# A change to a kernel

A Trainium2 kernel in Tile for eight cores. Each change is traced through the code before it is run; then its result is given, and at the end why.

## The inputs

From the reference program:

~~~python
kernel_name = 'mk_decoder_postln_d1_seqx_r8_51a411'
~~~

The reference program's inputs, by name, type and shape, before any split over the cores:

~~~text
x: bfloat16 [4, 256, 256]
ctx_512: bfloat16 [4, 256, 64]
L0_attn_Wq: bfloat16 [256, 256]
L0_attn_Wk: bfloat16 [256, 64]
L0_attn_Wv: bfloat16 [256, 64]
L0_attn_Wo: bfloat16 [256, 256]
L0_xattn_W0: bfloat16 [8, 64, 32]
L0_xattn_a_self0: bfloat16 [8, 32]
L0_xattn_a_neigh0: bfloat16 [8, 32]
L0_xattn_b0: bfloat16 [8, 32]
L0_xattn_W1: bfloat16 [8, 256, 32]
L0_xattn_a_self1: bfloat16 [8, 32]
L0_xattn_a_neigh1: bfloat16 [8, 32]
L0_xattn_b1: bfloat16 [8, 32]
L0_ffn_gate_w: bfloat16 [256, 8]
L0_ffn_gate_b: bfloat16 [8]
L0_ffn_w1: bfloat16 [8, 256, 1024]
L0_ffn_b1: bfloat16 [8, 1024]
L0_ffn_w2: bfloat16 [8, 1024, 256]
L0_ffn_b2: bfloat16 [8, 256]
~~~

## The kernel

This version passes the check below. Parts that the changes do not touch are left out, as marked.

~~~python
import numpy as np
import concourse.bass as bass
from concourse import mybir
from concourse.kernels.custom_comms.operand import DstId, remote_transfer
from concourse.libnrt import PhysicalAddress, get_dma_mask_from_physical, logical_to_physical_core_id
BF = mybir.dt.bfloat16
F32 = mybir.dt.float32
F32R = mybir.dt.float32r
U32 = mybir.dt.uint32
I32 = mybir.dt.int32
ACT = mybir.ActivationFunctionType
ALU = mybir.AluOpType
AX = mybir.AxisListType
ENG = mybir.EngineType
G8 = [list(range(8))]
ISQ = float(1.0 / np.sqrt(np.float32(8.0)))
def input_shard_spec():
    return {
        "x": (("core_a", "core_b"), None, None),
        "ctx_512": (("core_a", "core_b"), None, None),
    }
def _tables():
# ... lines 23 to 36 left out
    causal, bias = [], []
# ... lines 38 to 45 left out
def _route(arm, rank, sender=None):
    def phys_of(r):
        return logical_to_physical_core_id(arm.logical - arm.logical % 8 + r, arm.node_id_4, trn_type="TRN2")
    phys = phys_of(rank)
    mask = get_dma_mask_from_physical(arm.pa.phys if sender is None else phys_of(sender), phys)
    pa = PhysicalAddress.from_phys(phys)
    return DstId(rid=pa.rid, pnc=pa.pnc), [e for e in range(16) if mask >> e & 1]
def _mask(engines):
    return sum(1 << e for e in engines)
def kernel(tc, ins, outs):
# ... lines 56 to 62 left out
    sel_t = nc.inline_tensor(sel_np, name="tab_sel")
    with (
        tc.tile_pool(name="sb", bufs=1) as sb,
        tc.tile_pool(name="wk", bufs=3) as wk,
        tc.tile_pool(name="ps_sc", bufs=4, space=bass.MemoryType.PSUM) as ps_sc,
        tc.tile_pool(name="ps_mm", bufs=2, space=bass.MemoryType.PSUM) as ps_mm,
        tc.tile_pool(name="ps_pv", bufs=2, space=bass.MemoryType.PSUM) as ps_pv,
        tc.manual_schedule(),
    ):
        def sct(name):
            return ps_sc.tile([128, 512], F32, name=name, tag="sc")
        def mmt(name):
            return ps_mm.tile([128, 512], F32, name=name, tag="mm")
        def pvt(name):
            return ps_pv.tile([128, 512], F32, name=name, tag="pv")
        wz = sb.tile([128, 512], BF, name="wz")
        nc.vector.memset(wz[:], 0.0)
        identf = sb.tile([128, 128], F32, name="identf")
        nc.gpsimd.memset(identf[:], 0.0)
        nc.gpsimd.affine_select(out=identf[:], in_=identf[:], compare_op=ALU.not_equal, fill=1.0, base=0, pattern=[[-1, 128]], channel_multiplier=1)
        ident = sb.tile([128, 128], BF, name="ident")
        nc.gpsimd.tensor_copy(ident[:], identf[:])
        def busy(dst, n):
            for _ in range(n):
                nc.tensor.matmul(dst[:], lhsT=wz[:, 0:128], rhs=wz[:], start=True, stop=True)
        busy(pvt("warm"), 7)
        x_sb = sb.tile([128, 2, 256], BF, name="x_sb")
        nc.sync.dma_start(out=x_sb[:], in_=ins["x"][0].rearrange("(t p) d -> p t d", p=128))
        wkk = sb.tile([128, 2, 64], BF, name="wkk")
        nc.scalar.dma_start(out=wkk[:], in_=ins["L0_attn_Wk"].rearrange("(k p) n -> p k n", p=128))
        wq = sb.tile([128, 2, 256], BF, name="wq")
        nc.scalar.dma_start(out=wq[:], in_=ins["L0_attn_Wq"].rearrange("(k p) n -> p k n", p=128))
        rope = sb.tile([128, 2, 256], F32, name="rope")
        nc.sync.dma_start(out=rope[:], in_=rope_t[:, :].rearrange("p (s n) -> p s n", s=2))
        misc = sb.tile([128, misc_np.shape[1]], F32, name="misc")
# ... lines 98 to 103 left out
        wv = sb.tile([128, 2, 64], BF, name="wv")
# ... lines 105 to 110 left out
        cmask = sb.tile([128, 64], F32, name="cmask")
        nc.sync.dma_start(out=cmask[:], in_=causal_t[bass.ds(sp_par, 1), :, :].rearrange("a p f -> (a p) f"))
        ctx = sb.tile([128, 2, 64], BF, name="ctx")
        ctx_src = ins["ctx_512"][0].rearrange("(i two) d -> i two d", two=2)
        nc.sync.dma_start(out=ctx[:, 0, :], in_=ctx_src[:, bass.ds(sp_par, 1), :])
        nc.sync.dma_start(out=ctx[:, 1, :], in_=ctx_src[:, bass.ds(sp_opar, 1), :])
        w0 = sb.tile([64, 8, 32], BF, name="w0")
        nc.sync.dma_start(out=w0[:], in_=ins["L0_xattn_W0"].rearrange("h f o -> f h o"))
        def bload(key, rows, n, eng=nc.sync):
            t = sb.tile([rows, n], BF, name="bc_" + key)
            ap = ins[key][:]
            if len(ins[key].shape) == 2:
                ap = ap.rearrange("h o -> (h o)")
            eng.dma_start(out=t[:], in_=ap.rearrange("(a n) -> a n", a=1).broadcast_to([rows, n]))
            return t
        as0 = bload("L0_xattn_a_self0", 64, 256)
        an0 = bload("L0_xattn_a_neigh0", 64, 256)
        b0r = bload("L0_xattn_b0", 1, 256, nc.gpsimd)
        selr = sb.tile([8, 8, 128], F32R, name="selr")
        nc.gpsimd.dma_start(out=selr[:].bitcast(F32), in_=sel_t[:, :].rearrange("k (h n) -> k h n", h=8))
        fw1 = sb.tile([128, 8, 2, 1024], BF, name="fw1")
        fw2 = sb.tile([128, 8, 8, 256], BF, name="fw2")
        def wload(e):
            nc.sync.dma_start(out=fw1[:, e], in_=ins["L0_ffn_w1"][e].rearrange("(k p) f -> p k f", p=128))
            nc.sync.dma_start(out=fw2[:, e], in_=ins["L0_ffn_w2"][e].rearrange("(b p) d -> p b d", p=128))
        wload(0)
        wo = sb.tile([64, 4, 256], BF, name="wo")
# ... lines 138 to 140 left out
        xq = sb.tile([128, 256], BF, name="xq")
        nc.sync.dma_start(out=xq[:], in_=ins["x"][0].rearrange("(i two) d -> i two d", two=2)[:, bass.ds(sp_par, 1), :])
        w1g = sb.tile([128, 2, 8, 32], BF, name="w1g")
        for k in range(2):
            nc.sync.dma_start(out=w1g[:, k], in_=ins["L0_xattn_W1"][:, 128 * k:128 * k + 128, :].rearrange("h f o -> f h o"))
        cbias = sb.tile([128, 256], F32, name="cbias")
        nc.sync.dma_start(out=cbias[:], in_=bias_t[bass.ds(sp_par, 1), :, :].rearrange("a p f -> (a p) f"))
        as1 = bload("L0_xattn_a_self1", 128, 256)
        an1 = bload("L0_xattn_a_neigh1", 128, 256)
        b1r = bload("L0_xattn_b1", 1, 256)
        for e in range(1, 5):
            wload(e)
        gb = bload("L0_ffn_gate_b", 128, 8)
        gw = sb.tile([128, 2, 8], BF, name="gw")
        nc.sync.dma_start(out=gw[:], in_=ins["L0_ffn_gate_w"].rearrange("(k p) e -> p k e", p=128))
        fb1 = sb.tile([64, 128], BF, name="fb1")
        nc.sync.dma_start(out=fb1[:], in_=ins["L0_ffn_b1"].rearrange("e (b p) -> (e b) p", p=128))
        fb2 = sb.tile([8, 256], BF, name="fb2")
        nc.sync.dma_start(out=fb2[:], in_=ins["L0_ffn_b2"][:, :])
        nc.scalar.preload_act_table_set("natural_log_exp_and_others")
        vpad = sb.tile([128, 2, 8 * 144], F32R, name="vpad", tag="vpad")
        nc.gpsimd.memset(vpad[:].bitcast(F32), 0.0)
        vdiag = vpad[:].rearrange("p b (g c) -> p b g c", c=144)
        nc.gpsimd.memset(vdiag[:, :, :, 64:72].bitcast(F32), 1.0)
        eps_t = sb.tile([128, 1], F32, name="eps_t")
        nc.gpsimd.memset(eps_t[:], 1e-5)
        ones_r = sb.tile([1, 128], BF, name="ones_r")
        nc.gpsimd.memset(ones_r[:], 1.0)
        ones_c = sb.tile([128, 1], F32, name="ones_c")
        nc.gpsimd.memset(ones_c[:], 1.0)
        identp = sb.tile([128, 128], F32R, name="identp")
        nc.gpsimd.tensor_scalar(identp[:], identf[:], 0.8, None, op0=ALU.mult)
        identn = sb.tile([128, 128], F32R, name="identn")
        nc.gpsimd.tensor_scalar(identn[:], identf[:], -0.8, None, op0=ALU.mult)
        wkr = sb.tile([128, 2, 2, 256], BF, name="wkr")
        wk_src = wkk[:].rearrange("p k (g d) -> p (k g) d", g=8)[:, :, None, :].broadcast_to([128, 16, 4, 8])
        wk_src2 = wkk[:].rearrange("p k (g n two) -> p (k g) n two", g=8, two=2)
        nc.vector.tensor_copy(wkr[:, 0].rearrange("p k (g r d) -> p (k g) r d", g=8, r=4), wk_src)
        wk_dst = wkr[:, 1].rearrange("p k (g r n two) -> p (k g) r n two", g=8, r=4, two=2)
        for i in range(2):
            nc.vector.tensor_copy(wk_dst[:, :, :, :, i], wk_src2[:, :, None, :, 1 - i].broadcast_to([128, 16, 4, 4]))
        wqs = sb.tile([128, 2, 256], BF, name="wqs")
        wq_p = wq[:].rearrange("p k (n two) -> p (k n) two", two=2)
        wqs_p = wqs[:].rearrange("p k (n two) -> p (k n) two", two=2)
        for i in range(2):
            nc.scalar.copy(wqs_p[:, :, i], wq_p[:, :, 1 - i])
        xT = sb.tile([128, 2, 256], BF, name="xT")
        for k in range(2):
            tp = ps_mm.tile([128, 256], BF, name="tp", tag="mm")
            for t in range(2):
                nc.tensor.transpose(tp[:, 128 * t:128 * t + 128], x_sb[:, t, 128 * k:128 * k + 128], ident[:])
            nc.vector.tensor_copy(xT[:, k, :], tp[:])
        xTo = xT[:].rearrange("p k (i two) -> p k two i", two=2)
        rope_own = rope[:].rearrange("p s (i two) -> p s two i", two=2)
        kT = sb.tile([128, 2, 256], F32R, name="kT")
        qr = sb.tile([128, 2, 128], F32, name="qr")
        qbd = sb.tile([128, 2, 4, 128], F32R, name="qbd", tag="qbd")
        kps, qps = [], []
        def proj(b):
            kp = mmt("kp") if b == 0 else pvt("kp")
            qp = mmt("qp") if b == 0 else pvt("qp")
            kps.append(kp)
            qps.append(qp)
            for i in range(2):
                for k in range(2):
                    nc.tensor.matmul(kp[:, 256 * i:256 * i + 256], lhsT=wkr[:, i, k, 128 * b:128 * b + 128], rhs=xT[:, k, :], start=(k == 0), stop=(k == 1))
            for i, w in ((0, wq), (1, wqs)):
                for k in range(2):
                    nc.tensor.matmul(qp[:, 128 * i:128 * i + 128], lhsT=w[:, k, 128 * b:128 * b + 128], rhs=xTo[:, k, bass.ds(pe_par, 1), :], start=(k == 0), stop=(k == 1))
        def rotate(b):
            kt = wk.tile([128, 2, 256], F32, name="kt", bufs=2)
            nc.vector.tensor_tensor(kt[:].rearrange("p s n -> p (s n)"), kps[b][:], rope[:].rearrange("p s n -> p (s n)"), op=ALU.mult)
            nc.gpsimd.tensor_tensor(kT[:, b, :], kt[:, 0, :], kt[:, 1, :], op=ALU.add)
            qt = wk.tile([128, 2, 128], F32, name="qt", bufs=2)
# ... lines 215 to 231 left out
        def qk(b, t, gi):
            sc = sct("sc")
            rows = slice(32 * gi, 32 * gi + 32)
            if t == 0:
                nc.tensor.matmul(sc[:], lhsT=kT[rows, b, 0:128], rhs=qbd[rows, b].rearrange("p j q -> p (j q)"), start=True, stop=True, tile_position=(32 * gi, 0))
            else:
                nc.tensor.matmul(sc[:, 0:256].rearrange("p (j q) -> p j q", j=4), lhsT=kT[rows, b, 128:256], rhs=qbd[rows, b, :, 64:128], start=True, stop=True, tile_position=(32 * gi, 0))
            return sc
        def expo(t, sc):
            w = 128 if t == 0 else 64
            pt = wk.tile([128, 4, w], F32R, name=f"pt{t}", tag=f"pt{t}", bufs=6)
            nc.scalar.activation(pt[:], sc[:, 0:4 * w].rearrange("p (j q) -> p j q", j=4), ACT.Exp, scale=ISQ)
            return pt
        def mask(pt, eng=nc.vector):
            eng.tensor_tensor(pt[:, :, 0:64], pt[:, :, 0:64].bitcast(F32), cm4, op=ALU.mult)
        def pv_acc(b, t, gi, pt):
            g = 4 * b + gi
            lhs = vpad[:, t, 136 * g:136 * g + 128]
            lo = pvs[0][:, 0:256].rearrange("p (j q) -> p j q", j=4)
            hi = pvs[1][:, 0:256].rearrange("p (j q) -> p j q", j=4)
            if t == 0:
                nc.tensor.matmul(lo, lhsT=lhs, rhs=pt[:, :, 0:64], start=(g == 0), stop=(g == 7))
                nc.tensor.matmul(hi, lhsT=lhs, rhs=pt[:, :, 64:128], start=(g == 0), stop=False)
            else:
                nc.tensor.matmul(hi, lhsT=lhs, rhs=pt[:], start=False, stop=(g == 7))
        oT = sb.tile([64, 4, 128], F32R, name="oT")
        def normalise(half):
            src = pvs[half]
            yield
            lns = wk.tile([64, 256], F32, name="lns", tag="pt1", bufs=6)
            nc.scalar.activation(lns[:], src[64:128, 0:256], ACT.Ln)
            rs = wk.tile([64, 256], F32, name="rs", tag="pt1", bufs=6)
            nc.scalar.activation(rs[:], lns[:], ACT.Exp, scale=-1.0)
            yield
            nc.vector.tensor_tensor(oT[:, :, 64 * half:64 * half + 64], src[0:64, 0:256].rearrange("p (j q) -> p j q", j=4), rs[:].rearrange("p (j q) -> p j q", j=4), op=ALU.mult)
        ctp = ps_mm.tile([64, 2, 128], BF, name="ctp", tag="mm")
# ... lines 268 to 278 left out
        tmp0 = sb.tile([64, 2, 8, 32], F32, name="tmp0")
        for i, a in enumerate((as0, an0)):
            nc.gpsimd.tensor_tensor(tmp0[:, i], w0[:], a[:].rearrange("p (h o) -> p h o", h=8), op=ALU.mult)
        def fold(dst, src, n, part):
            w = 16
            while w:
                d = dst if w == 1 else src[:, :, 0:w]
                nc.gpsimd.tensor_tensor(d, src[:, :, 0:w], src[:, :, w:2 * w], op=ALU.add)
                w //= 2
        wsn0 = sb.tile([64, 16, 1], F32R, name="wsn0")
        fold(wsn0[:], tmp0[:].rearrange("p s h o -> p (s h) o"), 16, 64)
        wor = sb.tile([64, 4, 256], F32R, name="wor")
        for i in range(4):
            mask(pts[i])
        cT = sb.tile([64, 2, 128], BF, name="cT")
        cTr = sb.tile([64, 2, 128], F32R, name="cTr")
        kmx = sb.tile([128, 2], F32, name="kmx")
        qmx = sb.tile([128, 2], F32, name="qmx")
        okf = sb.tile([128, 2], F32, name="okf")
        oki = sb.tile([1, 1], I32, name="oki")
        def bound(stage):
# ... lines 300 to 307 left out
            else:
                okp = mmt("okp")
                nc.tensor.matmul(okp[0:1, 0:2], lhsT=ones_c[:], rhs=okf[:], start=True, stop=True)
                nc.vector.tensor_reduce(oki[:], okp[0:1, 0:2], axis=AX.X, op=ALU.min)
        norm0, norm1 = normalise(0), normalise(1)
        for i in range(4, 22, 2):
# ... lines 314 to 322 left out
            if i < 16:
                for k in pair:
                    mask(pts[k], nc.gpsimd if tiles[k][1] and tiles[k][2] == 1 else nc.vector)
            if i == 4:
                nc.vector.tensor_copy(cT[:], ctp[:])
                nc.gpsimd.tensor_copy(cTr[:], cT[:])
            if i == 6:
                bound(0)
# ... lines 331 to 336 left out
        next(norm0, None)
        stp = mmt("stp")
        nc.tensor.matmul(stp[0:8, 0:256], lhsT=wsn0[:, 8:16, 0], rhs=cTr[:].rearrange("p r n -> p (r n)"), start=True, stop=True)
        nc.tensor.matmul(stp[:, 256:264], lhsT=cTr[:, 0, :], rhs=wsn0[:, 0:8, 0], start=True, stop=True)
        s0 = sb.tile([128, 2, 8], F32, name="s0")
        t0 = sb.tile([8, 256], F32R, name="t0")
        nc.vector.tensor_copy(t0[:], stp[0:8, 0:256])
        nc.vector.tensor_copy(s0[:, 0], stp[:, 256:264])
        nc.vector.tensor_scalar(s0[:, 1], stp[:, 256:264], -1.0, None, op0=ALU.mult)
        nc.gpsimd.tensor_copy(wor[:], wo[:])
        def spread(banks, r, t, order=(0, 1, 2, 3)):
            w = 256 if r is None else 128
            for h in [2 * b + i for b in order for i in range(2)]:
                c = 256 * (h % 2) + 128 * (r or 0)
                nc.tensor.matmul(banks[h // 2][:, c:c + w], lhsT=selr[:, h, :], rhs=t, start=(h % 2 == 0 and not r), stop=False, skip_group_check=True)
        def bend(h, banks, sv, A, act, c0=0, c1=256):
            src = banks[h // 2][:, 256 * (h % 2) + c0:256 * (h % 2) + c1]
            if act:
                nc.scalar.activation(A[:, h, c0:c1], src, ACT.Relu, bias=sv[:, 1, h:h + 1], scale=-1.0)
            else:
                nc.vector.tensor_scalar(A[:, h, c0:c1], src, sv[:, 0, h:h + 1], 0.0, op0=ALU.add, op1=ALU.min)
        def addback(h, banks, A, act):
            dst = banks[h // 2][:, 256 * (h % 2):256 * (h % 2) + 256]
            nc.tensor.matmul(dst, lhsT=(identp if act else identn)[:], rhs=A[:, h, :], start=False, stop=True, skip_group_check=True)
        next(norm1, None)
        okv = nc.values_load(oki[0:1, 0:1], engines=[ENG.PE, ENG.Activation, ENG.DVE], min_val=0, max_val=128)
        banks0 = [sct("tb") for _ in range(4)]
        spread(banks0, None, t0[:], (0, 1))
        A0 = sb.tile([128, 8, 256], F32R, name="A0", tag="A")
        bend(2, banks0, s0, A0, False)
        for h in range(2):
            bend(h, banks0, s0, A0, True)
        w1r = sb.tile([128, 2, 272], F32R, name="w1r")
        nc.gpsimd.tensor_copy(w1r[:, :, 0:256], w1g[:].rearrange("p k h o -> p k (h o)"))
        wide = tc.alloc_semaphore("wide")
        with tc.If(okv < 128):
            fs = [wk.tile([128, 2, 256], F32, name="fs", tag="pt0", bufs=6) for _ in range(2)]
            ft = fs[0][:].rearrange("p a n -> p (a n)").rearrange("p (j q) -> p j q", j=4)
            sel32 = [wk.tile([32, 4, 128], F32R, name="sel32", tag="pt0", bufs=6) for _ in range(2)]
            mx = sb.tile([128, 32], F32, name="mx")
            mbd = wk.tile([32, 4, 128], F32R, name="mbd", tag="pt0", bufs=6)
            fe = wk.tile([128, 4, 128], F32R, name="fe", tag="pt0", bufs=6)
            fl = wk.tile([64, 256], F32, name="fl", tag="pt1", bufs=6)
            fp0, fp1 = mmt("fp0"), mmt("fp1")
            finished = {}
            with tc.tile_critical(name="wide", done=finished):
                count = [0]
                def step(eng, ops):
                    if count[0]:
                        eng.wait_ge(wide, count[0])
                    for what, a, kw in ops:
                        last = getattr(eng, what)(*a, **kw)
                    last.then_inc(wide, 1)
                    count[0] += 1
                def op(what, *a, **kw):
                    return (what, a, kw)
                V, S, T = nc.vector, nc.scalar, nc.tensor
                step(V, [op("tensor_copy", sel32[c][:], grp8[:, 4 * c:4 * c + 4, None].broadcast_to([32, 4, 128])) for c in range(2)])
                for g in range(8):
# ... lines 396 to 400 left out
                    for c, fp in enumerate((fp0, fp1)):
                        step(V, [op("tensor_tensor", fs[c][:], fp[:].rearrange("p (j n) -> p j n", j=2), cbias[:, None, :].broadcast_to([128, 2, 256]), op=ALU.add)])
                    step(V, [op("tensor_reduce", mx[:, 4 * g + 2 * c:4 * g + 2 * c + 2], fs[c][:], axis=AX.X, op=ALU.max) for c in range(2)])
                step(T, [op("transpose", fp0[0:32, 0:128], mx[:], identf[:])])
                step(V, [op("scalar_tensor_tensor", mbd[:], fp0[0:32, None, 0:128].broadcast_to([32, 4, 128]), -1.0, rep4[:, :, None].broadcast_to([32, 4, 128]), op0=ALU.mult, op1=ALU.mult)])
                for t in range(2):
                    q0, w = 64 * t, 128 - 64 * t
                    for g in range(8):
                        b, rows = g // 4, slice(32 * (g % 4), 32 * (g % 4) + 32)
                        sc = fp1[:, 0:4 * w].rearrange("p (j q) -> p j q", j=4)
                        step(T, [op("matmul", sc, lhsT=sel32[g // 4][:, g % 4, :], rhs=mbd[:, :, q0:128], start=True, stop=False)])
                        step(T, [op("matmul", sc, lhsT=kT[rows, b, 128 * t:128 * t + 128], rhs=qbd[rows, b, :, q0:128], start=False, stop=True, tile_position=(32 * (g % 4), 0))])
                        step(V, [op("tensor_scalar", ft[:, :, 0:w], sc, 0.0, None, op0=ALU.min)])
                        step(S, [op("activation", fe[:, :, 0:w], ft[:, :, 0:w], ACT.Exp, scale=ISQ)])
                        step(V, [op("tensor_tensor", fe[:, :, 0:64], fe[:, :, 0:64].bitcast(F32), cm4, op=ALU.mult)])
                        lhs = vpad[:, t, 136 * g:136 * g + 128]
                        hi = pvs[1][:, 0:256].rearrange("p (j q) -> p j q", j=4)
                        if t == 0:
                            step(T, [
                                op("matmul", pvs[0][:, 0:256].rearrange("p (j q) -> p j q", j=4), lhsT=lhs, rhs=fe[:, :, 0:64], start=(g == 0), stop=(g == 7)),
                                op("matmul", hi, lhsT=lhs, rhs=fe[:, :, 64:128], start=(g == 0), stop=False),
                            ])
                        else:
                            step(T, [op("matmul", hi, lhsT=lhs, rhs=fe[:, :, 0:64], start=False, stop=(g == 7))])
                for half in range(2):
                    step(S, [op("activation", fl[:], pvs[half][64:128, 0:256], ACT.Ln)])
                    step(S, [op("activation", fl[:], fl[:], ACT.Exp, scale=-1.0)])
                    step(V, [op("tensor_tensor", oT[:, :, 64 * half:64 * half + 64], pvs[half][0:64, 0:256].rearrange("p (j q) -> p j q", j=4), fl[:].rearrange("p (j q) -> p j q", j=4), op=ALU.mult)])
                finished[(wide, count[0])] = [*fs, *sel32, mx, mbd, fe, fl, fp0, fp1, pvs[0], pvs[1], oT]
        yp = mmt("yp")
        for j in range(4):
            nc.tensor.matmul(yp[:, 0:256], lhsT=oT[:, j, :], rhs=wor[:, j, :], start=(j == 0), stop=(j == 3))
        feat0 = sb.tile([128, 2, 8, 66], BF, name="feat0")
        nc.gpsimd.memset(feat0[:, :, :, 32:33], 1.0)
        for r in range(2):
            fp = mmt("fp")
            nc.tensor.matmul(fp[:, 0:256], lhsT=cT[:, r, :], rhs=w0[:].rearrange("p h o -> p (h o)"), start=True, stop=False)
            nc.tensor.matmul(fp[:, 0:256], lhsT=ones_r[:], rhs=b0r[:], start=False, stop=True)
            fs0 = wk.tile([128, 8, 32], F32, name="fs0", tag="pt1", bufs=6)
            nc.scalar.copy(fs0[:], fp[:, 0:256].rearrange("p (h o) -> p h o", h=8))
            nc.gpsimd.tensor_copy(feat0[:, r, :, 0:32], fs0[:])
            nc.gpsimd.tensor_tensor(feat0[:, r, :, 33:65], fs0[:], feat0[:, r, :, 0:32], op=ALU.subtract)
        tmp1 = sb.tile([128, 2, 2, 256], F32, name="tmp1")
        for i, a in enumerate((as1, an1)):
            for k in range(2):
                nc.gpsimd.tensor_tensor(tmp1[:, k, i, :], w1g[:, k].rearrange("p h o -> p (h o)"), a[:], op=ALU.mult)
        for k in range(2):
            fold(w1r[:, k, 256:272].rearrange("p (n a) -> p n a", a=1), tmp1[:, k].rearrange("p s (h o) -> p (s h) o", h=8), 16, 128)
        def ln_stats(src, nm, st=None):
            if st is None:
                st = sb.tile([128, 6], F32, name="st" + nm)
                nc.vector.bn_stats(st[:], src)
            mv = sb.tile([128, 2], F32, name="mv" + nm)
            nc.vector.bn_aggr(mv[:], st[:])
            lv = sb.tile([128, 1], F32, name="lv" + nm)
            nc.scalar.activation(lv[:], mv[:, 1:2], ACT.Ln, bias=eps_t[:])
            rstd = sb.tile([128, 1], F32, name="rstd" + nm)
            nc.scalar.activation(rstd[:], lv[:], ACT.Exp, scale=-0.5)
            return mv, rstd
        def layernorm(dst, src, nm, st=None):
            mv, rstd = ln_stats(src, nm, st)
            nc.vector.tensor_scalar(dst, src, mv[:, 0:1], rstd[:], op0=ALU.subtract, op1=ALU.mult)
        spread(banks0, None, t0[:], (2, 3))
        x1p = sb.tile([128, 256], F32, name="x1p")
        nc.vector.tensor_tensor(x1p[:], yp[:, 0:256], xq[:], op=ALU.add)
        x1 = sb.tile([128, 256], F32, name="x1")
        mv1, rstd1 = ln_stats(x1p[:], "1")
        bend(3, banks0, s0, A0, False)
        for h in range(4, 8):
            bend(h, banks0, s0, A0, True)
        for h in range(8):
            addback(h, banks0, A0, h not in (2, 3))
        nc.vector.tensor_scalar(x1[:], x1p[:], mv1[:, 0:1], rstd1[:], op0=ALU.subtract, op1=ALU.mult)
        mk = sb.tile([128, 2, 128], F32, name="mk")
        x1v = x1[:].rearrange("p (i two) -> p two i", two=2)
        for i, par in enumerate((dve_par, dve_opar)):
            nc.vector.tensor_scalar(mk[:, i:i + 1, :], x1v[:, bass.ds(par, 1), :], 1.0, 1e10, op0=ALU.subtract, op1=ALU.mult)
        mkf = mk[:].rearrange("p r i -> p (r i)")
        def gat(l, banks, feats, sv, A, finish):
            nm = sb.tile([128, 8], F32, name=f"nm{l}")
            P = sb.tile([128, 8, 256], BF, name=f"P{l}", tag="P")
            e = sb.tile([128, 9, 256], F32, name=f"e{l}", tag="vpad")
            pos = [mmt("po") for _ in range(2)]
            ptps, PTs = {}, {}
            def spin(n):
                for _ in range(n):
                    nc.tensor.matmul(pos[1][:, 256:512], lhsT=wz[:, 0:128], rhs=wz[:, 0:256], start=False, stop=False, skip_group_check=True)
            def te(h):
                nc.vector.tensor_tensor_reduce(out=e[:, h, :], in0=banks[h // 2][:, 256 * (h % 2):256 * (h % 2) + 256], in1=mkf, scale=-1.0, scalar=3.0e38, op0=ALU.add, op1=ALU.min, accum_out=nm[:, h:h + 1])
                nc.scalar.activation(P[:, h, :], e[:, h, :], ACT.Exp, bias=nm[:, h:h + 1], scale=-1.0)
            def pt_pe(hp):
                ptps[hp] = ps_pv.tile([128, 2, 2, 128], BF, name="ptp", tag="pv")
                for hh in range(2):
                    for r in range(2):
                        nc.tensor.transpose(ptps[hp][:, hh, r, :], P[:, 2 * hp + hh, 128 * r:128 * r + 128], ident[:])
            def pt_evac(hp):
                PTs[hp] = wk.tile([128, 2, 2, 128], BF, name="PT", tag="PT")
                nc.vector.tensor_copy(PTs[hp][:], ptps[hp][:])
            def pv(hp):
                pov = pos[hp // 2][:, 0:132].rearrange("p (h c) -> p h c", h=4)
                for hh in range(2):
                    h4, h = 2 * (hp % 2) + hh, 2 * hp + hh
                    for r in range(2):
                        nc.tensor.matmul(pov[:, h4, :], lhsT=PTs[hp][:, hh, r, :], rhs=feats[r][:, h, 0:33], start=(h4 == 0 and r == 0), stop=False, skip_group_check=True)
                        nc.tensor.matmul(pov[:, h4, 0:32], lhsT=PTs[hp][:, hh, r, :], rhs=feats[r][:, h, 33:65], start=False, stop=(r == 1), skip_group_check=True)
            zs = {}
            def norm(half):
                pov = pos[half][:, 0:132].rearrange("p (h c) -> p h c", h=4)
                rc = sb.tile([128, 4, 1], F32, name=f"rc{l}{half}")
                nc.vector.reciprocal(rc[:], pov[:, :, 32:33])
                z = sb.tile([128, 128], F32, name=f"z{l}{half}")
                nc.vector.tensor_tensor(z[:].rearrange("p (h o) -> p h o", h=4), pov[:, :, 0:32], rc[:].broadcast_to([128, 4, 32]), op=ALU.mult)
                ex = sb.tile([128, 128], F32, name=f"ex{l}{half}")
                nc.scalar.activation(ex[:], z[:], ACT.Exp)
                m = sb.tile([128, 128], F32, name=f"m{l}{half}")
                if l == 0:
                    nc.vector.tensor_scalar(m[:], z[:], 0.0, None, op0=ALU.max)
                else:
                    nc.vector.scalar_tensor_tensor(m[:], z[:], 0.0, x1[:, 128 * half:128 * half + 128], op0=ALU.max, op1=ALU.add)
                zs[half] = (ex, m)
            def elu(half, dst):
                ex, m = zs[half]
                nc.vector.scalar_tensor_tensor(dst, ex[:], 1.0, m[:], op0=ALU.min, op1=ALU.add)
            if l == 0:
                for h in range(4):
                    te(h)
            else:
                for b in range(4):
                    spread(banks, 1, t1n[:], (b,))
                    for h in (2 * b, 2 * b + 1):
                        bend(h, banks, sv, A, h % 2, 128, 256)
# ... lines 532 to 538 left out
            pt_pe(0)
            spin(3)
            te(5)
            pt_evac(0)
            te(6)
            pt_pe(1)
            pv(0)
            spin(3)
            te(7)
            pt_evac(1)
            pt_pe(2)
            pv(1)
            pt_evac(2)
            norm(0)
            pt_pe(3)
            pv(2)
            pt_evac(3)
            pv(3)
            finish(elu, norm)
        hT = sb.tile([128, 2, 128], F32R, name="hT")
        def fin0(elu, norm):
            hs, hTps = [], []
            for half in range(2):
                hs.append(sb.tile([128, 128], F32, name=f"h{half}"))
                hTps.append(pvt("hTp"))
            def turn(half):
                elu(half, hs[half][:])
                nc.tensor.transpose(hTps[half][:, 0:128], hs[half][:], identf[:])
            turn(0)
            norm(1)
            nc.vector.tensor_scalar(hT[:, 0, :], hTps[0][:, 0:128], -1.0, None, op0=ALU.add)
            turn(1)
            nc.vector.tensor_scalar(hT[:, 1, :], hTps[1][:, 0:128], -1.0, None, op0=ALU.add)
        gat(0, banks0, [feat0[:, 0], feat0[:, 1]], s0, A0, fin0)
        t1p = mmt("t1p")
        f1p = mmt("f1p")
        nc.tensor.matmul(f1p[:, 0:256], lhsT=ones_r[:], rhs=b1r[:], start=True, stop=False, skip_group_check=True)
        for k in range(2):
            nc.tensor.matmul(t1p[0:8, 0:128], lhsT=w1r[:, k, 264:272], rhs=hT[:, k, :], start=(k == 0), stop=(k == 1))
            nc.tensor.matmul(f1p[:, 0:272], lhsT=hT[:, k, :], rhs=w1r[:, k, :], start=False, stop=(k == 1), skip_group_check=True)
        t1o = sb.tile([8, 128], F32R, name="t1o")
        nc.vector.tensor_copy(t1o[:], t1p[0:8, 0:128])
        s1 = sb.tile([128, 2, 8], F32, name="s1")
        f1o = sb.tile([128, 8, 66], BF, name="f1o")
        nc.gpsimd.memset(f1o[:, :, 32:33], 1.0)
        nc.gpsimd.memset(f1o[:, :, 65:66], 0.0)
        f1v = f1p[:, 0:256].rearrange("p (h o) -> p h o", h=8)
        nc.scalar.copy(f1o[:, :, 0:32], f1v)
        nc.vector.tensor_copy(s1[:, 0], f1p[:, 256:264])
        nc.vector.tensor_scalar(s1[:, 1], f1p[:, 256:264], -1.0, None, op0=ALU.mult)
        nc.vector.tensor_tensor(f1o[:, :, 33:65], f1v, f1o[:, :, 0:32], op=ALU.subtract)
        banks1 = [sct("tb") for _ in range(4)]
        spread(banks1, 0, t1o[:])
        f1n = sb.tile([128, 8, 66], BF, name="f1n")
        t1n = sb.tile([8, 128], F32R, name="t1n")
        with tc.collective(replica_groups=G8, shared_outs=[t1n[:], f1n[:]], sems=3) as cc:
            passed = cc.remote_sem_update_broadcast(cc.sems[2]).ins
            for arm in tc.SwitchCoreId([ENG.Pool], n=512):
                dst, eng = _route(arm, (arm.logical % 8) ^ 1)
                cc.remote_dma_fused([remote_transfer(dst_ids=[dst], dma_engine_mask=_mask(eng[:8]), remote_sem=cc.sems[0].sem, src=t1o[:], dst=t1n[:])])
                cc.remote_dma_fused([remote_transfer(dst_ids=[dst], dma_engine_mask=_mask(eng), remote_sem=cc.sems[1].sem, src=f1o[:], dst=f1n[:])])
            cc.wait_inc(cc.sems[0], 8, acquire=[t1n[:]])
            cc.wait_inc(cc.sems[1], 16, acquire=[f1n[:]])
            cc.wait_inc(cc.sems[2], passed.remote_sem_inc(), block_collective=True)
        nc.gpsimd.tensor_copy(fw1[0:1, 5, 0, 0:1], f1n[0:1, 0, 0:1])
        for e in range(5, 8):
            wload(e)
        A1 = sb.tile([128, 8, 256], F32R, name="A1", tag="A")
        x2p = sb.tile([128, 256], F32, name="x2p")
        st2 = sb.tile([128, 2, 6], F32, name="st2")
        def fin1(elu, norm):
            for half in range(2):
                if half:
                    norm(1)
                part = x2p[:, 128 * half:128 * half + 128]
                elu(half, part)
                nc.vector.bn_stats(st2[:, half, :], part)
        for h in range(8):
            bend(h, banks1, s1, A1, h % 2, 0, 128)
        busy(pvt("busy"), 5)
        gat(1, banks1, [f1o[:], f1n[:]], s1, A1, fin1)
        x2 = sb.tile([128, 256], F32, name="x2")
        layernorm(x2[:], x2p[:], "2", st2)
        warm2 = sct("warm2")
        busy(warm2, 8)
        nc.scalar.preload_act_table_set("gelu_apprx_tanh_and_others")
        gwf = sb.tile([128, 2, 8], F32, name="gwf")
        nc.gpsimd.tensor_copy(gwf[:], gw[:])
        b2r = sb.tile([8, 256], F32R, name="b2r")
        nc.gpsimd.tensor_copy(b2r[:], fb2[:])
        b1p = ps_mm.tile([128, 64], BF, name="b1p", tag="mm")
        nc.tensor.transpose(b1p[:], fb1[:], ident[0:64, 0:64])
        b1T = sb.tile([128, 64], F32, name="b1T")
        x2Tp = mmt("x2Tp")
        for k in range(2):
            nc.tensor.transpose(x2Tp[:, 128 * k:128 * k + 128], x2[:, 128 * k:128 * k + 128], identf[:])
        x2Tb = sb.tile([128, 2, 128], BF, name="x2Tb")
        nc.vector.tensor_copy(x2Tb[:].rearrange("p k n -> p (k n)"), x2Tp[:, 0:256])
        nc.vector.tensor_copy(b1T[:], b1p[:])
        x2T = sb.tile([128, 2, 128], F32, name="x2T")
        nc.vector.tensor_copy(x2T[:].rearrange("p k n -> p (k n)"), x2Tp[:, 0:256])
        hids = []
        def gemm1(e):
            hid = wk.tile([128, 8, 128], BF, name="hid", tag="pt0", bufs=6)
            for q in range(2):
                hp = sct("hp")
                for f in range(4):
                    fb = 4 * q + f
                    for k in range(2):
                        nc.tensor.matmul(hp[:, 128 * f:128 * f + 128], lhsT=fw1[:, e, k, 128 * fb:128 * fb + 128], rhs=x2Tb[:, k, :], start=(k == 0), stop=(k == 1))
                for f in range(4):
                    fb = 4 * q + f
                    nc.scalar.activation(hid[:, fb, :], hp[:, 128 * f:128 * f + 128], ACT.Gelu_apprx_tanh, bias=b1T[:, 8 * e + fb:8 * e + fb + 1])
            hids.append(hid)
# ... lines 653 to 656 left out
        lg = sb.tile([128, 8], F32, name="lg")
        nc.vector.tensor_tensor(lg[:], lgp[:, 0:8], gb[:], op=ALU.add)
        mx8 = sb.tile([128, 8], F32, name="mx8")
        nc.vector.max(mx8[:], lg[:])
        ix8 = sb.tile([128, 8], U32, name="ix8")
        nc.vector.max_index(ix8[:], mx8[:], lg[:])
        ixf = sb.tile([128, 2], F32, name="ixf")
        nc.vector.tensor_copy(ixf[:], ix8[:, 0:2])
        dl = sb.tile([128, 1], F32, name="dl")
        nc.vector.tensor_tensor(dl[:], mx8[:, 0:1], mx8[:, 1:2], op=ALU.subtract)
        th = sb.tile([128, 1], F32, name="th")
        nc.scalar.activation(th[:], dl[:], ACT.Tanh, scale=0.5)
        wt = sb.tile([128, 2], F32, name="wt")
        nc.vector.tensor_scalar(wt[:, 0:1], th[:], 0.5, 0.5, op0=ALU.mult, op1=ALU.add)
        nc.vector.tensor_scalar(wt[:, 1:2], th[:], -0.5, 0.5, op0=ALU.mult, op1=ALU.add)
        oh = sb.tile([128, 2, 8], F32, name="oh")
        for k in range(2):
            nc.vector.tensor_scalar(oh[:, k, :], iota8, ixf[:, k:k + 1], wt[:, k:k + 1], op0=ALU.is_equal, op1=ALU.mult)
        comb = sb.tile([128, 8], F32, name="comb")
        nc.vector.tensor_tensor(comb[:], oh[:, 0, :], oh[:, 1, :], op=ALU.add)
        gemm1(1)
        acc = sb.tile([128, 256], F32, name="acc")
        cbT = sb.tile([8, 128], F32R, name="cbT")
# ... lines 680 to 696 left out
        ob = sb.tile([128, 256], BF, name="ob")
        layernorm(ob[:], acc[:], "3")
        oall = sb.tile([128, 8, 256], BF, name="oall", tag="qbd")
        nc.gpsimd.memset(oall[:], 0.0)
        with tc.collective(replica_groups=G8, shared_outs=[oall[:]], sems=1) as cc:
            for arm in tc.SwitchCoreId([ENG.Pool], n=512):
# ... lines 703 to 705 left out
                if rank == 0:
                    cc.wait_inc(cc.sems[0], sum(len(_route(arm, 0, r)[1]) for r in range(8)), acquire=[oall[:]])
        nc.sync.dma_start(
            out=out.rearrange("b (i two) d -> i b (two d)", two=2),
# ... lines 710 to 712 left out
~~~

## The check

Each version is built for the chip and then run in the instruction-level simulator with its race detector on. The run must end, and the outputs must be finite and agree with the reference within bounds. A version can fail by a data race, a semaphore race, a deadlock, NaN or inf, wrong values, a read of memory that it has not written, or a refusal by the build. The simulator fills memory that was never written with NaN and refuses most reads of bytes that still belong to an earlier tile. Tile gives a tile its slot at its first write; tiles of one tag take their slots in the order in which the code first writes them, while other ready work may be reordered; a deadlock over slots is found when the kernel is built.

## Change 1, to the kernel above

~~~diff
--- before.py
+++ after.py
@@ -126,8 +126,14 @@
         as0 = bload("L0_xattn_a_self0", 64, 256)
         an0 = bload("L0_xattn_a_neigh0", 64, 256)
         b0r = bload("L0_xattn_b0", 1, 256, nc.gpsimd)
-        selr = sb.tile([8, 8, 128], F32R, name="selr")
-        nc.gpsimd.dma_start(out=selr[:].bitcast(F32), in_=sel_t[:, :].rearrange("k (h n) -> k h n", h=8))
+        selr = sb.tile([128, 8, 128], F32R, name="selr")
+        nc.vector.memset(selr[:].bitcast(F32), 0.0)
+        t0 = sb.tile([128, 256], F32R, name="t0")
+        t1o = sb.tile([128, 128], F32R, name="t1o")
+        t1n = sb.tile([128, 128], F32R, name="t1n")
+        for t in (t0, t1o, t1n):
+            nc.vector.memset(t[:].bitcast(F32), 0.0)
+        nc.gpsimd.dma_start(out=selr[0:8].bitcast(F32), in_=sel_t[:, :].rearrange("k (h n) -> k h n", h=8))
         fw1 = sb.tile([128, 8, 2, 1024], BF, name="fw1")
         fw2 = sb.tile([128, 8, 8, 256], BF, name="fw2")
         def wload(e):
@@ -164,6 +170,8 @@
         nc.gpsimd.memset(vdiag[:, :, :, 64:72].bitcast(F32), 1.0)
         eps_t = sb.tile([128, 1], F32, name="eps_t")
         nc.gpsimd.memset(eps_t[:], 1e-5)
+        lnbig = sb.tile([128, 1], F32, name="lnbig")
+        nc.gpsimd.memset(lnbig[:], float(np.log(1e10)))
         ones_r = sb.tile([1, 128], BF, name="ones_r")
         nc.gpsimd.memset(ones_r[:], 1.0)
         ones_c = sb.tile([128, 1], F32, name="ones_c")
@@ -339,8 +347,7 @@
         nc.tensor.matmul(stp[0:8, 0:256], lhsT=wsn0[:, 8:16, 0], rhs=cTr[:].rearrange("p r n -> p (r n)"), start=True, stop=True)
         nc.tensor.matmul(stp[:, 256:264], lhsT=cTr[:, 0, :], rhs=wsn0[:, 0:8, 0], start=True, stop=True)
         s0 = sb.tile([128, 2, 8], F32, name="s0")
-        t0 = sb.tile([8, 256], F32R, name="t0")
-        nc.vector.tensor_copy(t0[:], stp[0:8, 0:256])
+        nc.vector.tensor_copy(t0[0:8], stp[0:8, 0:256])
         nc.vector.tensor_copy(s0[:, 0], stp[:, 256:264])
         nc.vector.tensor_scalar(s0[:, 1], stp[:, 256:264], -1.0, None, op0=ALU.mult)
         nc.gpsimd.tensor_copy(wor[:], wo[:])
@@ -432,20 +439,18 @@
             nc.tensor.matmul(yp[:, 0:256], lhsT=oT[:, j, :], rhs=wor[:, j, :], start=(j == 0), stop=(j == 3))
         feat0 = sb.tile([128, 2, 8, 66], BF, name="feat0")
         nc.gpsimd.memset(feat0[:, :, :, 32:33], 1.0)
+        fps = []
         for r in range(2):
-            fp = mmt("fp")
+            fp = mmt("fp") if r else pvt("fp")
             nc.tensor.matmul(fp[:, 0:256], lhsT=cT[:, r, :], rhs=w0[:].rearrange("p h o -> p (h o)"), start=True, stop=False)
             nc.tensor.matmul(fp[:, 0:256], lhsT=ones_r[:], rhs=b0r[:], start=False, stop=True)
+            fps.append(fp)
+        def feat(r):
             fs0 = wk.tile([128, 8, 32], F32, name="fs0", tag="pt1", bufs=6)
-            nc.scalar.copy(fs0[:], fp[:, 0:256].rearrange("p (h o) -> p h o", h=8))
+            nc.scalar.copy(fs0[:], fps[r][:, 0:256].rearrange("p (h o) -> p h o", h=8))
             nc.gpsimd.tensor_copy(feat0[:, r, :, 0:32], fs0[:])
             nc.gpsimd.tensor_tensor(feat0[:, r, :, 33:65], fs0[:], feat0[:, r, :, 0:32], op=ALU.subtract)
-        tmp1 = sb.tile([128, 2, 2, 256], F32, name="tmp1")
-        for i, a in enumerate((as1, an1)):
-            for k in range(2):
-                nc.gpsimd.tensor_tensor(tmp1[:, k, i, :], w1g[:, k].rearrange("p h o -> p (h o)"), a[:], op=ALU.mult)
-        for k in range(2):
-            fold(w1r[:, k, 256:272].rearrange("p (n a) -> p n a", a=1), tmp1[:, k].rearrange("p s (h o) -> p (s h) o", h=8), 16, 128)
+        feat(0)
         def ln_stats(src, nm, st=None):
             if st is None:
                 st = sb.tile([128, 6], F32, name="st" + nm)
@@ -464,17 +469,34 @@
         x1p = sb.tile([128, 256], F32, name="x1p")
         nc.vector.tensor_tensor(x1p[:], yp[:, 0:256], xq[:], op=ALU.add)
         x1 = sb.tile([128, 256], F32, name="x1")
-        mv1, rstd1 = ln_stats(x1p[:], "1")
+        st1 = sb.tile([128, 6], F32, name="st1")
+        nc.vector.bn_stats(st1[:], x1p[:])
+        mv1 = sb.tile([128, 2], F32, name="mv1")
+        nc.vector.bn_aggr(mv1[:], st1[:])
+        lv1, std1, big1, rstd1 = [sb.tile([128, 1], F32, name=n) for n in ("lv1", "std1", "big1", "rstd1")]
+        nc.scalar.activation(lv1[:], mv1[:, 1:2], ACT.Ln, bias=eps_t[:])
+        nc.scalar.activation(std1[:], lv1[:], ACT.Exp, scale=0.5)
+        nc.scalar.activation(big1[:], lv1[:], ACT.Exp, scale=-0.5, bias=lnbig[:])
+        feat(1)
+        nc.scalar.activation(rstd1[:], lv1[:], ACT.Exp, scale=-0.5)
         bend(3, banks0, s0, A0, False)
+        tmp1 = sb.tile([128, 2, 2, 256], F32, name="tmp1")
+        for i, a in enumerate((as1, an1)):
+            for k in range(2):
+                nc.gpsimd.tensor_tensor(tmp1[:, k, i, :], w1g[:, k].rearrange("p h o -> p (h o)"), a[:], op=ALU.mult)
+        for k in range(2):
+            fold(w1r[:, k, 256:272].rearrange("p (n a) -> p n a", a=1), tmp1[:, k].rearrange("p s (h o) -> p (s h) o", h=8), 16, 128)
         for h in range(4, 8):
             bend(h, banks0, s0, A0, True)
         for h in range(8):
             addback(h, banks0, A0, h not in (2, 3))
-        nc.vector.tensor_scalar(x1[:], x1p[:], mv1[:, 0:1], rstd1[:], op0=ALU.subtract, op1=ALU.mult)
+        mst = sb.tile([128, 1], F32, name="mst")
+        nc.vector.tensor_tensor(mst[:], mv1[:, 0:1], std1[:], op=ALU.add)
         mk = sb.tile([128, 2, 128], F32, name="mk")
-        x1v = x1[:].rearrange("p (i two) -> p two i", two=2)
+        x1v = x1p[:].rearrange("p (i two) -> p two i", two=2)
         for i, par in enumerate((dve_par, dve_opar)):
-            nc.vector.tensor_scalar(mk[:, i:i + 1, :], x1v[:, bass.ds(par, 1), :], 1.0, 1e10, op0=ALU.subtract, op1=ALU.mult)
+            nc.vector.tensor_scalar(mk[:, i:i + 1, :], x1v[:, bass.ds(par, 1), :], mst[:], big1[:], op0=ALU.subtract, op1=ALU.mult)
+        x1m = (x1[:], x1p[:], mv1[:, 0:1], rstd1[:])
         mkf = mk[:].rearrange("p r i -> p (r i)")
         def gat(l, banks, feats, sv, A, finish):
             nm = sb.tile([128, 8], F32, name=f"nm{l}")
@@ -482,9 +504,11 @@
             e = sb.tile([128, 9, 256], F32, name=f"e{l}", tag="vpad")
             pos = [mmt("po") for _ in range(2)]
             ptps, PTs = {}, {}
+            spun = []
             def spin(n):
                 for _ in range(n):
-                    nc.tensor.matmul(pos[1][:, 256:512], lhsT=wz[:, 0:128], rhs=wz[:, 0:256], start=False, stop=False, skip_group_check=True)
+                    spun.append(n)
+                    nc.tensor.matmul(pos[1][:, 256:512], lhsT=wz[:, 0:128], rhs=wz[:, 0:256], start=len(spun) == 1, stop=False, skip_group_check=True)
             def te(h):
                 nc.vector.tensor_tensor_reduce(out=e[:, h, :], in0=banks[h // 2][:, 256 * (h % 2):256 * (h % 2) + 256], in1=mkf, scale=-1.0, scalar=3.0e38, op0=ALU.add, op1=ALU.min, accum_out=nm[:, h:h + 1])
                 nc.scalar.activation(P[:, h, :], e[:, h, :], ACT.Exp, bias=nm[:, h:h + 1], scale=-1.0)
@@ -503,24 +527,25 @@
                     for r in range(2):
                         nc.tensor.matmul(pov[:, h4, :], lhsT=PTs[hp][:, hh, r, :], rhs=feats[r][:, h, 0:33], start=(h4 == 0 and r == 0), stop=False, skip_group_check=True)
                         nc.tensor.matmul(pov[:, h4, 0:32], lhsT=PTs[hp][:, hh, r, :], rhs=feats[r][:, h, 33:65], start=False, stop=(r == 1), skip_group_check=True)
-            zs = {}
-            def norm(half):
+            rcs, zs, exs, ms = {}, {}, {}, {}
+            def norm_a(half):
                 pov = pos[half][:, 0:132].rearrange("p (h c) -> p h c", h=4)
-                rc = sb.tile([128, 4, 1], F32, name=f"rc{l}{half}")
-                nc.vector.reciprocal(rc[:], pov[:, :, 32:33])
-                z = sb.tile([128, 128], F32, name=f"z{l}{half}")
-                nc.vector.tensor_tensor(z[:].rearrange("p (h o) -> p h o", h=4), pov[:, :, 0:32], rc[:].broadcast_to([128, 4, 32]), op=ALU.mult)
-                ex = sb.tile([128, 128], F32, name=f"ex{l}{half}")
-                nc.scalar.activation(ex[:], z[:], ACT.Exp)
-                m = sb.tile([128, 128], F32, name=f"m{l}{half}")
+                rcs[half] = sb.tile([128, 4, 1], F32, name=f"rc{l}{half}")
+                nc.vector.reciprocal(rcs[half][:], pov[:, :, 32:33])
+            def norm_b(half):
+                pov = pos[half][:, 0:132].rearrange("p (h c) -> p h c", h=4)
+                zs[half] = sb.tile([128, 128], F32, name=f"z{l}{half}")
+                nc.vector.tensor_tensor(zs[half][:].rearrange("p (h o) -> p h o", h=4), pov[:, :, 0:32], rcs[half][:].broadcast_to([128, 4, 32]), op=ALU.mult)
+                exs[half] = sb.tile([128, 128], F32, name=f"ex{l}{half}")
+                nc.scalar.activation(exs[half][:], zs[half][:], ACT.Exp)
+            def norm_c(half):
+                ms[half] = sb.tile([128, 128], F32, name=f"m{l}{half}")
                 if l == 0:
-                    nc.vector.tensor_scalar(m[:], z[:], 0.0, None, op0=ALU.max)
+                    nc.vector.tensor_scalar(ms[half][:], zs[half][:], 0.0, None, op0=ALU.max)
                 else:
-                    nc.vector.scalar_tensor_tensor(m[:], z[:], 0.0, x1[:, 128 * half:128 * half + 128], op0=ALU.max, op1=ALU.add)
-                zs[half] = (ex, m)
+                    nc.vector.scalar_tensor_tensor(ms[half][:], zs[half][:], 0.0, x1[:, 128 * half:128 * half + 128], op0=ALU.max, op1=ALU.add)
             def elu(half, dst):
-                ex, m = zs[half]
-                nc.vector.scalar_tensor_tensor(dst, ex[:], 1.0, m[:], op0=ALU.min, op1=ALU.add)
+                nc.vector.scalar_tensor_tensor(dst, exs[half][:], 1.0, ms[half][:], op0=ALU.min, op1=ALU.add)
             if l == 0:
                 for h in range(4):
                     te(h)
@@ -548,15 +573,21 @@
             pt_evac(1)
             pt_pe(2)
             pv(1)
+            spin(3)
             pt_evac(2)
-            norm(0)
             pt_pe(3)
             pv(2)
+            spin(2)
             pt_evac(3)
+            norm_a(0)
+            norm_b(0)
             pv(3)
-            finish(elu, norm)
+            norm_a(1)
+            norm_c(0)
+            norm_b(1)
+            return finish(elu, norm_c)
         hT = sb.tile([128, 2, 128], F32R, name="hT")
-        def fin0(elu, norm):
+        def fin0(elu, norm_c):
             hs, hTps = [], []
             for half in range(2):
                 hs.append(sb.tile([128, 128], F32, name=f"h{half}"))
@@ -564,40 +595,40 @@
             def turn(half):
                 elu(half, hs[half][:])
                 nc.tensor.transpose(hTps[half][:, 0:128], hs[half][:], identf[:])
+            def proj1(k):
+                nc.tensor.matmul(t1p[0:8, 0:128], lhsT=w1r[:, k, 264:272], rhs=hT[:, k, :], start=(k == 0), stop=(k == 1))
+                nc.tensor.matmul(f1p[:, 0:272], lhsT=hT[:, k, :], rhs=w1r[:, k, :], start=False, stop=(k == 1), skip_group_check=True)
             turn(0)
-            norm(1)
+            t1p, f1p = mmt("t1p"), mmt("f1p")
+            nc.tensor.matmul(f1p[:, 0:256], lhsT=ones_r[:], rhs=b1r[:], start=True, stop=False, skip_group_check=True)
+            norm_c(1)
             nc.vector.tensor_scalar(hT[:, 0, :], hTps[0][:, 0:128], -1.0, None, op0=ALU.add)
             turn(1)
+            proj1(0)
             nc.vector.tensor_scalar(hT[:, 1, :], hTps[1][:, 0:128], -1.0, None, op0=ALU.add)
-        gat(0, banks0, [feat0[:, 0], feat0[:, 1]], s0, A0, fin0)
-        t1p = mmt("t1p")
-        f1p = mmt("f1p")
-        nc.tensor.matmul(f1p[:, 0:256], lhsT=ones_r[:], rhs=b1r[:], start=True, stop=False, skip_group_check=True)
-        for k in range(2):
-            nc.tensor.matmul(t1p[0:8, 0:128], lhsT=w1r[:, k, 264:272], rhs=hT[:, k, :], start=(k == 0), stop=(k == 1))
-            nc.tensor.matmul(f1p[:, 0:272], lhsT=hT[:, k, :], rhs=w1r[:, k, :], start=False, stop=(k == 1), skip_group_check=True)
-        t1o = sb.tile([8, 128], F32R, name="t1o")
-        nc.vector.tensor_copy(t1o[:], t1p[0:8, 0:128])
+            proj1(1)
+            nc.vector.tensor_copy(t1o[0:8], t1p[0:8, 0:128])
+            return f1p
+        f1p = gat(0, banks0, [feat0[:, 0], feat0[:, 1]], s0, A0, fin0)
         s1 = sb.tile([128, 2, 8], F32, name="s1")
+        nc.vector.tensor_copy(s1[:, 0], f1p[:, 256:264])
+        nc.vector.tensor_scalar(s1[:, 1], f1p[:, 256:264], -1.0, None, op0=ALU.mult)
         f1o = sb.tile([128, 8, 66], BF, name="f1o")
         nc.gpsimd.memset(f1o[:, :, 32:33], 1.0)
         nc.gpsimd.memset(f1o[:, :, 65:66], 0.0)
         f1v = f1p[:, 0:256].rearrange("p (h o) -> p h o", h=8)
         nc.scalar.copy(f1o[:, :, 0:32], f1v)
-        nc.vector.tensor_copy(s1[:, 0], f1p[:, 256:264])
-        nc.vector.tensor_scalar(s1[:, 1], f1p[:, 256:264], -1.0, None, op0=ALU.mult)
         nc.vector.tensor_tensor(f1o[:, :, 33:65], f1v, f1o[:, :, 0:32], op=ALU.subtract)
         banks1 = [sct("tb") for _ in range(4)]
         spread(banks1, 0, t1o[:])
         f1n = sb.tile([128, 8, 66], BF, name="f1n")
-        t1n = sb.tile([8, 128], F32R, name="t1n")
-        with tc.collective(replica_groups=G8, shared_outs=[t1n[:], f1n[:]], sems=3) as cc:
+        with tc.collective(replica_groups=G8, shared_outs=[t1n[0:8], f1n[:]], sems=3) as cc:
             passed = cc.remote_sem_update_broadcast(cc.sems[2]).ins
             for arm in tc.SwitchCoreId([ENG.Pool], n=512):
                 dst, eng = _route(arm, (arm.logical % 8) ^ 1)
-                cc.remote_dma_fused([remote_transfer(dst_ids=[dst], dma_engine_mask=_mask(eng[:8]), remote_sem=cc.sems[0].sem, src=t1o[:], dst=t1n[:])])
+                cc.remote_dma_fused([remote_transfer(dst_ids=[dst], dma_engine_mask=_mask(eng[:8]), remote_sem=cc.sems[0].sem, src=t1o[0:8], dst=t1n[0:8])])
                 cc.remote_dma_fused([remote_transfer(dst_ids=[dst], dma_engine_mask=_mask(eng), remote_sem=cc.sems[1].sem, src=f1o[:], dst=f1n[:])])
-            cc.wait_inc(cc.sems[0], 8, acquire=[t1n[:]])
+            cc.wait_inc(cc.sems[0], 8, acquire=[t1n[0:8]])
             cc.wait_inc(cc.sems[1], 16, acquire=[f1n[:]])
             cc.wait_inc(cc.sems[2], passed.remote_sem_inc(), block_collective=True)
         nc.gpsimd.tensor_copy(fw1[0:1, 5, 0, 0:1], f1n[0:1, 0, 0:1])
@@ -606,16 +637,16 @@
         A1 = sb.tile([128, 8, 256], F32R, name="A1", tag="A")
         x2p = sb.tile([128, 256], F32, name="x2p")
         st2 = sb.tile([128, 2, 6], F32, name="st2")
-        def fin1(elu, norm):
+        def fin1(elu, norm_c):
             for half in range(2):
                 if half:
-                    norm(1)
+                    norm_c(1)
                 part = x2p[:, 128 * half:128 * half + 128]
                 elu(half, part)
                 nc.vector.bn_stats(st2[:, half, :], part)
         for h in range(8):
             bend(h, banks1, s1, A1, h % 2, 0, 128)
-        busy(pvt("busy"), 5)
+        nc.vector.tensor_scalar(x1m[0], x1m[1], x1m[2], x1m[3], op0=ALU.subtract, op1=ALU.mult)
         gat(1, banks1, [f1o[:], f1n[:]], s1, A1, fin1)
         x2 = sb.tile([128, 256], F32, name="x2")
         layernorm(x2[:], x2p[:], "2", st2)
~~~

### Trace

1. Hunks in order.
- `selr`, `t0`, `t1o`, `t1n` become 128-partition F32R tiles, zeroed by `nc.vector.memset`; the DMA fills `selr[0:8]`.
- `lnbig` [128,1] F32 is added, set on gpsimd.
- The `t0` copy targets `t0[0:8]`.
- `fp` for r=0 moves from tag `mm` to `pv`; the evacuation becomes `feat(r)`; `tmp1`/`fold` move later.
- `ln_stats(x1p,"1")` is opened up, adding `std1`, `big1`, `mst`; `mk` is built from `x1p`; the `x1` write moves after the collective.
- `spin` gets `start=len(spun) == 1`, with two more calls.
- `norm` splits into `norm_a/b/c`; `gat` returns `finish(...)`.
- `t1p`, `f1p`, the projections and the `t1o` copy move into `fin0`; the `s1` writes move up.
- The collective uses `[0:8]` slices; `busy(pvt("busy"), 5)` goes.
- Partly left out: `_tables`, `bound`, `gat`, `rotate`. Nothing below rests on their unseen lines.

2. K of `spread` grows from 8 to 128: `lhsT=selr[:, h, :]` is [128,128] and `rhs=t` is [128,256] or [128,128]. Who writes rows 8 to 127? `selr` is memset whole, then rows 0..7 come by DMA. The overlap is a tracked write after write on one tile, so the Pool-issued DMA follows the DVE memset. `t0` is memset whole, then `tensor_copy(t0[0:8], stp[0:8, 0:256])`. `t1o` likewise gets `t1o[0:8]`. For `t1n`, rows 0..7 are remote and the rest memset. Every row read is written; rows 8 and up add 0·0, so each sum keeps its value.

3. Are these memsets legal? They go through `.bitcast(F32)`, as the zeroing of `vpad`, also an F32R matmul operand, does. The tiles already reserved their bytes on all partitions, so widening costs nothing per partition. New space is four [128,1] tiles; no space sum is needed.

4. Can a peer's write to `t1n[0:8]` meet this core's memset? The memset is near the top of the DVE stream, and the tile is passed as `shared_outs=[t1n[0:8], f1n[:]]`, so the collective's ready signal depends on earlier accesses to those bytes. The kernel has this shape at the end: `nc.gpsimd.memset(oall[:], 0.0)` followed by `shared_outs=[oall[:]]`. Transfer source and destination are still [8,128], with `eng[:8]` and a wait for 8, so the count is unchanged. The reader `spread(banks, 1, t1n[:], (b,))` overlaps `acquire=[t1n[0:8]]` and comes later. No unordered pair appears.

5. Tag `pv`, two slots. First writes run `pvs[0]`, `pvs[1]`, `fp` (r=0), `ptp` 0..3, `hTp` 0..1, then layer 1's `ptp`. The new `fp` needs a `pvs` slot. On PE it follows the `yp` matmuls, which read all of `oT`, itself made from both `pvs` halves; the conditional block also lists `pvs` in `finished`. The slot therefore comes free. `feat(0)` reads `fp` on ACT before any `ptp` is needed. In `gat`, `ptp` 2 follows `pt_evac(0)` and `ptp` 3 follows `pt_evac(1)`. Dropping `busy` removes one tenant and no reader.

6. Tag `mm`, two slots. First writes: `yp`, `fp` (r=1), `po[1]` (by `spin`), `po[0]` (by `pv(0)`), `f1p`, `t1p`. Could `po` wait for ever? `yp` is released by the `x1p` add on DVE. `fp` r=1 is released by `feat(1)`, which sits on ACT behind `lv1`, `std1`, `big1`; these need only `x1p`, which needs `yp`. PE's later addbacks wait for ACT bends that come after `feat(1)`. The chain runs one way.
For `f1p`, the bias matmul comes after the first `hTp` transpose. All readers of both `po` tiles are `norm_a`/`norm_b`, emitted before `finish`; `norm_c(1)` reads only `zs`. No DVE instruction ahead of those reads needs `f1p`. That question ends without a cycle.

7. Accumulation bits in `pos[1]`. Layer 0: `spin(3)` starts at trip 1 with True and clears the bank's bits; trips 2 and 3 use False. The second and last `spin(3)` and `spin(2)` calls use False. `pv(2)` opens with `h4 == 0 and r == 0`, clears the bank, and sets columns 0..32. The Trainium skill (PSUM) says a matmul without `first_mm` overwrites where the bit is clear, so `spin(2)` writes zeros in 256..511 only. `pv(3)` then fills columns 66..131, whose bits are clear, first by overwrite and then by adding the 33:65 part. No spin carries start after `pv(2)`: the `spun` list, fresh per `gat` call, excludes it.

8. Bank sharing by engines: `norm_a(0)`/`norm_b(0)` read `pos[0]` while PE writes `pos[1]`, another bank. `norm_a(1)` is emitted after `pv(3)`, so its read of column 32 of all four heads waits for the matmuls. `s1` on DVE and `nc.scalar.copy(f1o...)` on ACT share `f1p`'s bank; per the same page the hardware does not arbitrate, but dependency tracking serializes a same-bank pair within one tensor.

9. Arithmetic of `mk`. Before: ((x1p−m)·rstd − 1)·1e10. After: (x1p − (m+std))·big, with std=exp(0.5·lv) and big=exp(−0.5·lv + ln 1e10). These agree algebraically. Does Exp's table error matter? The Trainium skill (ScalarE) gives up to 165 ULP, about 1e-5 relative. Here `std1` and `big1` are [P,1], so the offset and factor errors are common to a row; the offset cancels in the row's softmax. Differences of x1p times 1e10 still dominate and keep their order, since subtraction and a positive scale are monotone. Magnitudes near 1e10 stay finite. Only a near tie at the rounding level could flip, and x1p is an fp32 sum.

10. Is `x1` read before its moved write? Its printed reader is `norm_c` with l=1, inside `gat(1, ...)`, one statement after the new write. Its inputs `x1p`, `mv1`, `rstd1` have their own names in the bufs=1 pool and are never reallocated. The `mk` instruction takes two [128,1] F32 scalars, the operand form `layernorm` uses.

11. `fin0` data flow: elu 0, transpose, `hT[:, 0]`, elu 1, transpose, `proj1(0)`, `hT[:, 1]`, `proj1(1)`. `f1p[:, 0:256]` opens with start; columns 256..271 have clear bits at `proj1(0)`, which overwrites, and k=1 adds. `t1p` starts at k=0. `w1r[:, k, 256:272]` is folded on Pool before `gat(0)`, and the tile was made earlier. `t1p`, `f1p` are bound before `proj1` is called, and `return f1p` passes back through `return finish(elu, norm_c)`.

12. `fold` and `feat` on Pool use SBUF only: ACT copies PSUM to `fs0`, then Pool reads it. Both halves of `feat0` are written before `pv(0)` reads them. The `pt1` ring has six buffers and each `fs0` has finite readers.

13. Weighing: no printed line yields an unwritten read, a slot cycle, a lost partial sum or a changed formula. The riskiest new access is the peer's write into `t1n[0:8]` over a locally memset tile, closed by `shared_outs=[t1n[0:8], f1n[:]]`. Next is the reworked mask's rounding, whose offset and factor errors are common to a row. The forecast is a pass.

Verdict before the run: it passes the check (chance of passing: 86 in 100).

### Result

The version passed the check.

## Why change 1 passed

A near version read memory that it had not written, or went out of bounds:

~~~text
concourse.bass_interp.WorkerFailure: Worker process crashed during simulation: 1 (exit code 1), 2 (exit code 1), 5 (exit code 1), 6 (exit code 1), 7 (exit code 1), 8 (exit code 1)
Worker 1 raised RuntimeError: Attempt to read data for psum tensor po_2084 (id: 56) accessed memory that's potentially conflicting with
- po_886 (line 75, id: 42)
(The other workers' errors are in this exception's `raised`, and on stderr.)
~~~

From that version to this one:

~~~diff
--- before.py
+++ after.py
@@ -505,7 +505,9 @@
             pos = [mmt("po") for _ in range(2)]
             ptps, PTs = {}, {}
+            spun = []
             def spin(n):
                 for _ in range(n):
-                    nc.tensor.matmul(pos[1][:, 256:512], lhsT=wz[:, 0:128], rhs=wz[:, 0:256], start=False, stop=False, skip_group_check=True)
+                    spun.append(n)
+                    nc.tensor.matmul(pos[1][:, 256:512], lhsT=wz[:, 0:128], rhs=wz[:, 0:256], start=len(spun) == 1, stop=False, skip_group_check=True)
             def te(h):
                 nc.vector.tensor_tensor_reduce(out=e[:, h, :], in0=banks[h // 2][:, 256 * (h % 2):256 * (h % 2) + 256], in1=mkf, scale=-1.0, scalar=3.0e38, op0=ALU.add, op1=ALU.min, accum_out=nm[:, h:h + 1])
~~~

The weak place is `spin` writing `pos[1][:, 256:512]`, columns that no `pv` opens. The change adds `spin(2)` after `pv(2)`. `pv(2)` opens with `h4 == 0 and r == 0`, which clears the bank's written-bits; `spin(2)` then sets them again on columns 256 to 511, and they outlive the layer 0 tile.

In the near version every spin has `start=False`. The Trainium skill (PSUM) says such a matmul accumulates where the bit is set, so layer 1's first spin reads bytes left by layer 0. The message says this: a read for `po_2084` conflicts with `po_886`. These are layer 1's and layer 0's `pos[1]`, since of the two `po` tiles only `pos[1]` is written on those columns, by `spin`. `t1p` sat between them in the slot, and `t1p[0:8, 0:128]` clears only the first quadrant; had `f1p` sat there, its start on all 128 partitions would have cleared layer 0's bits, though `proj1` would then have set `f1p`'s own on columns 256 to 271.

`start=len(spun) == 1` with a `spun` list made anew in each `gat` makes the tile's first spin clear the bits and overwrite. The kernel before the change used `start=False` safely at layer 1 because its printed spins all came before `pv(2)`, whose start left columns 256 to 511 clear.

On a chip the stray add would likely be harmless: `wz` is zero and no printed line reads those columns (not run).

The trace in hindsight. The forecast was right, but the trace missed the risk that the near version hit. Step 7 came nearest: it saw trip 1 clear the bits and `spun` start anew. It followed bits only inside one tile, never from layer 0's `po` to layer 1's, and step 6's `mm` list ends at `t1p`, before layer 1's tiles.

Step 5 is false in "First writes run `pvs[0]`": `pvt("warm")` is written first, and `kp` and `qp` of b=1 use that tag too. Step 6's `mm` list starts late in the same way: `tp`, `stp` and others of that tag are written before `yp`. Step 9's "up to 165 ULP" is the measurement on [1,2); the page computes 187 over [-10,10].

Step 4's ready-signal ordering rested on a guess about the builder, and step 5's `pvs` order on left-out lines. Step 1's "Nothing below rests on their unseen lines" is therefore too strong: step 7 also counts the spins of `gat`, of which lines 532 to 538 are not printed. The pass settles the doubts on `t1n` and the mask for the simulator only; those on the slots were settled when the kernel was built.

To carry over. When a change adds matmuls with `start=False` after the last `start=True` in a PSUM bank, check which written-bits they leave for the slot's next tile, and whether that tile's first matmul on those columns clears them.
